# A change to a kernel

A Trainium2 kernel in raw Bass. Each change is traced through the code before it is run; then its result is given, and at the end why.

## The inputs

The reference program's inputs, by name, type and shape:

~~~text
dense_ctx: float32 [2048, 16]
ids: int32 [2048, 40]
tbl_0: float32 [12500, 32]
tbl_1: float32 [12500, 32]
tbl_2: float32 [12500, 32]
tbl_3: float32 [125000, 32]
tbl_4: float32 [1250, 32]
tbl_5: float32 [1250, 32]
tbl_6: float32 [125000, 32]
tbl_7: float32 [12500, 32]
tbl_8: float32 [1250, 32]
tbl_9: float32 [1250, 32]
tbl_10: float32 [125000, 32]
tbl_11: float32 [1250, 32]
tbl_12: float32 [1250, 32]
tbl_13: float32 [1000, 32]
tbl_14: float32 [12500, 32]
tbl_15: float32 [1000, 32]
tbl_16: float32 [1000, 32]
tbl_17: float32 [125000, 32]
tbl_18: float32 [1000, 32]
tbl_19: float32 [12500, 32]
tbl_20: float32 [1000, 32]
tbl_21: float32 [1000, 32]
tbl_22: float32 [12500, 32]
tbl_23: float32 [1000, 32]
tbl_24: float32 [12500, 32]
tbl_25: float32 [1000, 32]
tbl_26: float32 [1250, 32]
tbl_27: float32 [125000, 32]
tbl_28: float32 [12500, 32]
tbl_29: float32 [12500, 32]
tbl_30: float32 [1000, 32]
tbl_31: float32 [12500, 32]
tbl_32: float32 [12500, 32]
tbl_33: float32 [1000, 32]
tbl_34: float32 [12500, 32]
tbl_35: float32 [125000, 32]
tbl_36: float32 [1000, 32]
tbl_37: float32 [1250, 32]
tbl_38: float32 [1250, 32]
tbl_39: float32 [12500, 32]
W_top1: float32 [796, 512]
b_top1: float32 [512]
W_top2: float32 [512, 256]
b_top2: float32 [256]
W_top3: float32 [256, 1]
L0_rec_bilinear_matrices: float32 [780, 32, 32]
~~~

## The kernel

This version passes the check below.

~~~python
from contextlib import ExitStack
import concourse.bass as bass
from concourse import mybir
F32, BF16, I32 = mybir.dt.float32, mybir.dt.bfloat16, mybir.dt.int32
ALU, ACT = mybir.AluOpType, mybir.ActivationFunctionType
P = 128
BATCH, FIELDS, D, DENSE = 2048, 40, 32, 16
HID1, HID2 = 512, 256
BLK = 256
NB = BATCH // BLK
BT = BLK // P
GF = P // D
NG = FIELDS // GF
DMA = 16
def plan():
    units = []
    for G in range(NG):
        for a in range(G):
            units.append((G, a, [[(0, GF, GF * a + k)] for k in range(GF)]))
        i = GF * G
        one = [(0, 1, i + 3), (1, 2, i), (2, 3, i), (3, 4, i + 1)]
        two = [(0, 2, None), (2, 3, i + 1), (3, 4, i + 2)]
        units.append((G, G, [one, two]))
    if len(units) % 2:
        units[0:1] = [(0, 0, [c]) for c in units[0][2]]
    return units
UNITS = plan()
NU = len(UNITS)
FIRST_CHUNK = [sum(len(c) for _, _, c in UNITS[:u]) for u in range(NU + 1)]
CHUNKS = FIRST_CHUNK[NU]
LAST_UNIT_OF = [max(u for u in range(NU) if UNITS[u][0] == G) for G in range(NG)]
FIRST_UNIT_OF = [min(u for u in range(NU) if UNITS[u][0] == G) for G in range(NG)]
LAST_USE_OF = [max(u for u in range(NU) if UNITS[u][1] == g) for g in range(NG)]
SPAN = 8
ZCH = 4 * SPAN
ZT = -(-CHUNKS // ZCH)
H1T, H2T = HID1 // P, HID2 // P
HJ = H1T + H2T + 1
QUARTERS = P // D
PIECES = [8] + [32] * ((CHUNKS - 8) // 32)
PIECE_AT = [sum(PIECES[:p]) for p in range(len(PIECES) + 1)]
NP = len(PIECES)
WIDE = max(PIECES) // QUARTERS * P
assert PIECE_AT[NP] == CHUNKS and not any(n % QUARTERS for n in PIECES)
RING = 5
LAPS = NG // RING
AHEAD = 4
PRE = 3
TURN_AT = {g: FIRST_UNIT_OF[NG - 1] + 1 + 2 * g for g in range(AHEAD)}
TURN_AT |= {4: 3, 5: 7, 6: 12, 7: 18, 8: 25, 9: 33}
LATE = 6
TURN_FIRST = {g: FIRST_UNIT_OF[g] - (1 if g < LATE else 3) for g in range(1, NG)}
MLP_AT = [2, 3, 4, 5, 6, 7, 8]
def place(c):
    tile, r = divmod(c, ZCH)
    q, o = r % 4, r // 4
    return tile, q, o, o == 0, (o == SPAN - 1 or c + 4 >= CHUNKS)
class Turns:
    def __init__(self, first, last):
        self.high, self.low, self.parts, self.rows = {}, {}, {}, {}
        at = [(g, 0, TURN_FIRST[g]) for g in TURN_FIRST] if first else [(g, 0, TURN_AT[g]) for g in range(AHEAD, NG)]
        if not last:
            at += [(g, 1, TURN_AT[g]) for g in range(AHEAD)]
        for g, ahead, u in at:
            late = first and not ahead and g < LATE
            self.high[u if late else u - PRE] = (g, ahead)
            self.low[u if late else u - PRE + 1] = (g, ahead)
            self.parts[u] = (g, ahead)
            self.rows[u if late else u + 1] = (g, ahead)
def tower(nc, ids, dense, tables, m_wide, w1, b1, w2, b2, w3, out):
    ctx = ExitStack()
    with ctx:
        def sb(name, shape, dt):
            return ctx.enter_context(nc.sbuf_tensor(name, shape, dt))
        def sem(name):
            return ctx.enter_context(nc.semaphore(name))
        ident = sb("ident", [P, P], F32)
        identb = sb("identb", [P, P], BF16)
        sel = sb("sel", [P, GF * (SPAN - 1) + 32], F32)
        pass1 = sb("pass1", [P, CHUNKS, P], BF16)
        pass2 = sb("pass2", [P, CHUNKS, P], BF16)
        m_in = sb("m_in", [P, 2, WIDE], F32)
        m_parts = sb("m_parts", [P, 2, 3, WIDE], BF16)
        m_split = nc.dram_tensor("m_split", (NP, P, 3, WIDE), BF16, kind="Internal").ap()
        w1_sb = sb("w1_sb", [P, ZT, HID1], F32)
        w2_sb = sb("w2_sb", [P, H1T, HID2], F32)
        w3_sb = sb("w3_sb", [P, H2T], F32)
        b1_sb = sb("b1_sb", [P, H1T], F32)
        b2_sb = sb("b2_sb", [P, H2T], F32)
        idx_first = sb("idx_first", [P, BT, FIELDS], I32)
        idx = sb("idx", [P, LAPS, BT, FIELDS // LAPS], I32)
        rows = sb("rows", [P, RING, BT, P], F32)
        rest = sb("rest", [P, 2, BT, P], F32)
        parts = sb("parts", [P, 2, BT * GF, 4, D], BF16)
        xparts = sb("xparts", [P, FIELDS, BLK], BF16)
        xcols = sb("xcols", [P, NG, BLK], F32)
        prod = sb("prod", [P, 2, GF, BLK], F32)
        dpad = sb("dpad", [P, BT, 32], F32)
        z = sb("z", [P, ZT, BLK], F32)
        h1 = sb("h1", [P, H1T, BLK], F32)
        h2 = sb("h2", [P, H2T, BLK], F32)
        y = sb("y", [1, BLK], F32)
        Y = [ctx.enter_context(nc.psum_tensor(f"Y{k}", [P, GF, BLK], F32)) for k in range(2)]
        Z = [ctx.enter_context(nc.psum_tensor(f"Z{k}", [P, 512], F32)) for k in range(2)]
        turn = ctx.enter_context(nc.psum_tensor("turn", [P, 512], F32))
        H = ctx.enter_context(nc.psum_tensor("H", [P, 512], F32))
        turnb = turn[:, :].bitcast(BF16)
        s_zero = sem("s_zero")
        s_const = sem("s_const")
        s_idx_first = sem("s_idx_first")
        s_idx = [sem(f"s_idx{k}") for k in range(LAPS)]
        s_begun = sem("s_begun")
        s_rows = [sem(f"s_rows{k}") for k in range(RING)]
        s_hi = sem("s_hi")
        s_rest = sem("s_rest")
        s_mid = sem("s_mid")
        s_parts = sem("s_parts")
        s_turned = sem("s_turned")
        s_cols = sem("s_cols")
        s_y = sem("s_y")
        s_prod = sem("s_prod")
        s_z = sem("s_z")
        s_zs = sem("s_zs")
        s_h = sem("s_h")
        s_hs = sem("s_hs")
        s_min = [sem(f"s_min{k}") for k in range(2)]
        s_mh = sem("s_mh")
        s_mr = sem("s_mr")
        s_mm = sem("s_mm")
        s_ml = sem("s_ml")
        s_ms = [sem(f"s_ms{k}") for k in range(2)]
        s_m = [sem(f"s_m{p}") for p in range(NP)]
        s_w = sem("s_w")
        s_dense = sem("s_dense")
        s_out = sem("s_out")
        block = ctx.enter_context(nc.Block())
        def some(value):
            return not isinstance(value, int) or value > 0
        def rows_by(n, g):
            return (n * LAPS + g // RING + 1) * GF * BT * DMA
        def pieces_at(u):
            return [u + 2] if 0 <= u + 2 < NP else []
        @block.sync
        def _(sp):
            def load_idx(n, lap):
                if not isinstance(n, int):
                    for k in range(RING):
                        sp.wait_ge(s_rows[k], rows_by(n - 1, lap * RING + k))
                w = FIELDS // LAPS
                src = ids.rearrange("(n t p) f -> p n t f", t=BT, p=P)
                if isinstance(n, int):
                    src = src[:, n, :, lap * w:(lap + 1) * w]
                else:
                    src = src[:, bass.ds(n, 1), :, lap * w:(lap + 1) * w].rearrange("p n t f -> p (n t) f")
                sp.dma_start(idx[:, lap, :, :], src).then_inc(s_idx[lap], DMA)
            def load_dense(n):
                if some(n * ZT):
                    sp.wait_ge(s_z, n * ZT)
                src = dense.rearrange("(n t p) f -> p n t f", t=BT, p=P)
                if isinstance(n, int):
                    src = src[:, n, :, :]
                else:
                    src = src[:, bass.ds(n, 1), :, :].rearrange("p n t f -> p (n t) f")
                sp.dma_start(dpad[:, :, 32 - DENSE:32], src).then_inc(s_dense, DMA)
            def store(n):
                sp.wait_ge(s_hs, (n + 1) * HJ)
                dst = out.rearrange("(n b) o -> n (b o)", b=BLK)
                if isinstance(n, int):
                    dst = dst[n:n + 1, :]
                else:
                    dst = dst[bass.ds(n, 1), :]
                sp.dma_start(dst, y[:, :]).then_inc(s_out, DMA)
            sp.dma_start(idx_first[:, :, :], ids[0:BLK, :].rearrange("(t p) f -> p t f", p=P)).then_inc(s_idx_first, DMA)
            for lap in range(LAPS):
                load_idx(1, lap)
            sp.wait_ge(s_const, 1)
            def load_piece(p):
                w = PIECES[p] // QUARTERS * P
                at = PIECE_AT[p] // QUARTERS * P
                sp.dma_start(m_in[:, p % 2, 0:w], m_wide[:, at:at + w]).then_inc(s_min[p % 2], DMA)
            load_piece(0)
            load_piece(1)
            load_dense(0)
            for p in range(NP):
                w = PIECES[p] // QUARTERS * P
                sp.wait_ge(s_ml, p + 1)
                sp.dma_start(m_split[p, :, :, 0:w], m_parts[:, p % 2, :, 0:w]).then_inc(s_ms[p % 2], DMA)
                if p + 2 < NP:
                    load_piece(p + 2)
                sp.wait_ge(s_ms[p % 2], (p // 2 + 1) * DMA)
                for weights, row, part in ((pass1, 0, 0), (pass2, 0, 1), (pass1, 1, 0), (pass2, 1, 1),
                                           (pass1, 2, 0), (pass2, 2, 1), (pass1, 3, 2)):
                    dst = weights[D * row:D * (row + 1), PIECE_AT[p]:PIECE_AT[p + 1], :]
                    sp.dma_start(dst.rearrange("d (q c) n -> d q (c n)", q=QUARTERS),
                                 m_split[p, :, part, 0:w].rearrange("(q d) n -> d q n", d=D)).then_inc(s_m[p], DMA)
                if p == 3:
                    sp.dma_start(w1_sb[:, :, :], w1.rearrange("(t p) n -> p t n", p=P)).then_inc(s_w, DMA)
                    sp.dma_start(w2_sb[:, :, :], w2.rearrange("(t p) n -> p t n", p=P)).then_inc(s_w, DMA)
                    sp.dma_start(w3_sb[:, :], w3).then_inc(s_w, DMA)
                    sp.dma_start(b1_sb[:, :], b1).then_inc(s_w, DMA)
                    sp.dma_start(b2_sb[:, :], b2).then_inc(s_w, DMA)
            load_dense(1)
            with sp.Fori(0, NB - 2) as n:
                load_idx(n + 2, 0)
                store(n)
                load_idx(n + 2, 1)
                load_dense(n + 2)
            store(NB - 2)
            store(NB - 1)
            sp.wait_ge(s_out, NB * DMA)
        @block.gpsimd
        def _(pool):
            pool.memset(ident[:, :], 0.0).then_inc(s_zero, 1)
            pool.memset(identb[:, :], 0.0).then_inc(s_zero, 1)
            pool.memset(sel[:, :], 0.0).then_inc(s_zero, 1)
            pool.memset(dpad[:, :, 0:32 - DENSE], 0.0).then_inc(s_zero, 1)
            pool.wait_ge(s_zero, 4)
            for m in (ident, identb):
                pool.affine_select(out=m[:, :], in_=m[:, :], compare_op=ALU.not_equal, fill=1.0, base=0,
                                   pattern=[[-1, P]], channel_multiplier=1).then_inc(s_zero, 1)
            for s in range(GF):
                c = GF * (SPAN - 1) + s
                pool.wait_ge(s_zero, 6 + s)
                pool.memset(sel[D * s:D * (s + 1), c:c + 1], 1.0).then_inc(s_zero, 1)
            pool.wait_ge(s_zero, 6 + GF)
            pool.engine_nop().then_inc(s_const, 1)
            def gather(n):
                for lap in range(LAPS):
                    if isinstance(n, int):
                        pool.wait_ge(s_idx_first, DMA)
                    else:
                        pool.wait_ge(s_idx[lap], n * DMA)
                    for k in range(RING):
                        g = lap * RING + k
                        if some(2 * (n * NG + g - RING + 1)):
                            pool.wait_ge(s_turned, 2 * (n * NG + g - RING + 1))
                        pool.sem_inc(s_begun, 1)
                        for f in range(GF):
                            for t in range(BT):
                                at = GF * g + f if isinstance(n, int) else GF * k + f
                                which = idx_first[:, t, at:at + 1] if isinstance(n, int) else idx[:, lap, t, at:at + 1]
                                pool.indirect_dma_start(
                                    out=rows[:, k, t, D * f:D * (f + 1)], out_offset=None,
                                    in_=tables[GF * g + f],
                                    in_offset=bass.IndirectOffsetOnAxis(ap=which, axis=0),
                                ).then_inc(s_rows[k], DMA)
            gather(0)
            with pool.Fori(1, NB) as n:
                gather(n)
        @block.tensor
        def _(pe):
            def multiply(n, u, first):
                G, a, chunks = UNITS[u]
                if some(n * NU + u - 1):
                    pe.wait_ge(s_prod, n * NU + u - 1)
                pe.wait_ge(s_cols, 2 * (n * NG + a) + 1)
                for k, chunk in enumerate(chunks):
                    c = FIRST_CHUNK[u] + k
                    if first and c in PIECE_AT:
                        p = PIECE_AT.index(c)
                        pe.wait_ge(s_m[p], 7 * DMA)
                    for s0, s1, i in chunk:
                        x = xparts[:, GF * a if i is None else i, :]
                        last = pe.matmul(Y[u % 2][D * s0:D * s1, k, :], pass1[:, c, D * s0:D * s1], x,
                                         start=True, stop=i is None)
                    for s0, s1, i in chunk:
                        if i is not None:
                            last = pe.matmul(Y[u % 2][D * s0:D * s1, k, :], pass2[0:96, c, D * s0:D * s1],
                                             xparts[0:96, i, :], start=False, stop=True)
                last.then_inc(s_y, 1)
            def add_up(n, u):
                pe.wait_ge(s_prod, n * NU + u + 1)
                for k in range(len(UNITS[u][2])):
                    c = FIRST_CHUNK[u] + k
                    tile, q, o, start, stop = place(c)
                    final = tile == ZT - 1
                    bank = H if final else Z[tile % 2]
                    if c == ZCH * tile:
                        if final:
                            if some(n * HJ):
                                pe.wait_ge(s_hs, n * HJ)
                        elif tile < 2:
                            if some(n * ZT - ZT + tile + 5):
                                pe.wait_ge(s_zs, n * ZT - ZT + tile + 5)
                        else:
                            pe.wait_ge(s_zs, n * ZT + tile - 1)
                    last = pe.matmul(bank[32 * q:32 * q + 32, 0:BLK],
                                     sel[:, GF * (SPAN - 1 - o):GF * (SPAN - 1 - o) + 32],
                                     prod[:, u % 2, k, :], start=start, stop=stop)
                    if c % ZCH == ZCH - 1 or c == CHUNKS - 1:
                        last.then_inc(s_z, 1)
                    if final and q == 3 and start:
                        pe.wait_ge(s_dense, (n + 1) * DMA)
                        for t in range(BT):
                            pe.matmul(H[96:P, t * P:(t + 1) * P], dpad[:, t, :], ident[:, :],
                                      start=False, stop=False, skip_group_check=True)
            def turn_parts(n, g):
                gg = n * NG + g
                if some(2 * gg):
                    pe.wait_ge(s_cols, 2 * gg)
                pe.wait_ge(s_parts, gg + 1)
                for f in range(GF):
                    for t in range(BT):
                        last = pe.transpose(turnb[:, f * BLK + t * P:f * BLK + (t + 1) * P],
                                            parts[:, g % 2, t * GF + f, :, :].rearrange("p a d -> p (a d)"),
                                            identb[:, :])
                last.then_inc(s_turned, 1)
            def turn_rows(n, g):
                pe.wait_ge(s_cols, 2 * (n * NG + g) + 1)
                for t in range(BT):
                    last = pe.transpose(turn[:, t * P:(t + 1) * P], rows[:, g % RING, t, :], ident[:, :])
                last.then_inc(s_turned, 1)
            def mlp(n, j):
                if j == 0:
                    pe.wait_ge(s_zs, (n + 1) * ZT)
                else:
                    pe.wait_ge(s_hs, n * HJ + j)
                if j < H1T:
                    steps = [(w1_sb[:, k, j * P:(j + 1) * P], z[:, k, :]) for k in range(ZT)]
                elif j < H1T + H2T:
                    m = j - H1T
                    steps = [(w2_sb[:, k, m * P:(m + 1) * P], h1[:, k, :]) for k in range(H1T)]
                else:
                    steps = [(w3_sb[:, k:k + 1], h2[:, k, :]) for k in range(H2T)]
                for k, (w, x) in enumerate(steps):
                    last = pe.matmul(H[0:w.shape[1], 0:BLK], w, x, start=k == 0, stop=k == len(steps) - 1)
                last.then_inc(s_h, 1)
            def one_block(n, first, last):
                turns = Turns(first, last)
                for u in range(NU):
                    multiply(n, u, first)
                    if u:
                        add_up(n, u - 1)
                    elif not first:
                        add_up(n - 1, NU - 1)
                    if u in turns.parts:
                        g, ahead = turns.parts[u]
                        turn_parts(n + ahead, g)
                    if u in turns.rows:
                        g, ahead = turns.rows[u]
                        turn_rows(n + ahead, g)
                    if u in MLP_AT and not first:
                        mlp(n - 1, MLP_AT.index(u))
            pe.wait_ge(s_const, 1)
            turn_parts(0, 0)
            turn_rows(0, 0)
            one_block(0, True, False)
            pe.wait_ge(s_w, 5 * DMA)
            with pe.Fori(1, NB - 1) as n:
                one_block(n, False, False)
            one_block(NB - 1, False, True)
            add_up(NB - 1, NU - 1)
            for j in range(HJ):
                mlp(NB - 1, j)
        @block.scalar
        def _(act):
            def high(n, g):
                gg = n * NG + g
                act.wait_ge(s_rows[g % RING], rows_by(n, g))
                if some(2 * gg - 3):
                    act.wait_ge(s_turned, 2 * gg - 3)
                src = rows[:, g % RING, :, :].rearrange("p t (f d) -> p (t f) d", d=D)
                for a in (0, 3):
                    last = act.activation(parts[:, g % 2, :, a, :], src, ACT.Copy)
                last.then_inc(s_hi, 1)
            def middle(n, g):
                act.wait_ge(s_rest, n * NG + g + 1)
                act.activation(parts[:, g % 2, :, 1, :],
                               rest[:, g % 2, :, :].rearrange("p t (f d) -> p (t f) d", d=D),
                               ACT.Copy).then_inc(s_mid, 1)
            def save_parts(n, g):
                act.wait_ge(s_turned, 2 * (n * NG + g) + 1)
                if some(n * NU - NU + LAST_USE_OF[g] + 1):
                    act.wait_ge(s_y, n * NU - NU + LAST_USE_OF[g] + 1)
                act.activation(xparts[:, GF * g:GF * (g + 1), :].rearrange("p f b -> p (f b)"),
                               turnb[:, :], ACT.Copy).then_inc(s_cols, 1)
            def save_rows(n, g):
                act.wait_ge(s_turned, 2 * (n * NG + g) + 2)
                if some(n * NU - NU + LAST_UNIT_OF[g] + 1):
                    act.wait_ge(s_prod, n * NU - NU + LAST_UNIT_OF[g] + 1)
                act.activation(xcols[:, g, :], turn[:, 0:BLK], ACT.Copy).then_inc(s_cols, 1)
            def save_z(n, tile):
                act.wait_ge(s_z, n * ZT + tile + 1)
                if tile < ZT - 1:
                    if some(n * HJ - HJ + H1T):
                        act.wait_ge(s_h, n * HJ - HJ + H1T)
                bank = H if tile == ZT - 1 else Z[tile % 2]
                act.activation(z[:, tile, :], bank[:, 0:BLK], ACT.Copy).then_inc(s_zs, 1)
            def save_h(n, j):
                act.wait_ge(s_h, n * HJ + j + 1)
                if j < H1T:
                    act.activation(h1[:, j, :], H[:, 0:BLK], ACT.Relu, bias=b1_sb[:, j:j + 1]).then_inc(s_hs, 1)
                elif j < H1T + H2T:
                    m = j - H1T
                    act.activation(h2[:, m, :], H[:, 0:BLK], ACT.Relu, bias=b2_sb[:, m:m + 1]).then_inc(s_hs, 1)
                else:
                    if some(n * DMA):
                        act.wait_ge(s_out, n * DMA)
                    act.activation(y[:, :], H[0:1, 0:BLK], ACT.Copy).then_inc(s_hs, 1)
            def tiles_done(u):
                return [t for t in range(ZT) if FIRST_CHUNK[u] < min(ZCH * (t + 1), CHUNKS) <= FIRST_CHUNK[u + 1]]
            def pieces(u):
                for p in pieces_at(u):
                    w = PIECES[p] // QUARTERS * P
                    act.wait_ge(s_min[p % 2], (p // 2 + 1) * DMA)
                    if p >= 2:
                        act.wait_ge(s_ms[p % 2], p // 2 * DMA)
                    act.activation(m_parts[:, p % 2, 0, 0:w], m_in[:, p % 2, 0:w], ACT.Copy).then_inc(s_mh, 1)
                    act.wait_ge(s_mr, p + 1)
                    act.activation(m_parts[:, p % 2, 1, 0:w], m_in[:, p % 2, 0:w], ACT.Copy).then_inc(s_mm, 1)
            def one_block(n, first, last):
                turns = Turns(first, last)
                for u in range(NU):
                    if first:
                        pieces(u)
                    if u in turns.high:
                        g, ahead = turns.high[u]
                        high(n + ahead, g)
                        middle(n + ahead, g)
                    if u:
                        for t in tiles_done(u - 1):
                            save_z(n, t)
                    elif not first:
                        save_z(n - 1, ZT - 1)
                    if u in turns.parts:
                        g, ahead = turns.parts[u]
                        save_parts(n + ahead, g)
                    if u in turns.rows:
                        g, ahead = turns.rows[u]
                        save_rows(n + ahead, g)
                    if u in MLP_AT and not first:
                        save_h(n - 1, MLP_AT.index(u))
            pieces(-2)
            pieces(-1)
            high(0, 0)
            middle(0, 0)
            save_parts(0, 0)
            save_rows(0, 0)
            one_block(0, True, False)
            act.wait_ge(s_w, 5 * DMA)
            with act.Fori(1, NB - 1) as n:
                one_block(n, False, False)
            one_block(NB - 1, False, True)
            save_z(NB - 1, ZT - 1)
            for j in range(HJ):
                save_h(NB - 1, j)
        @block.vector
        def _(dve):
            def left(n, g):
                dve.wait_ge(s_hi, n * NG + g + 1)
                dve.tensor_tensor(rest[:, g % 2, :, :].rearrange("p t (f d) -> p (t f) d", d=D),
                                  rows[:, g % RING, :, :].rearrange("p t (f d) -> p (t f) d", d=D),
                                  parts[:, g % 2, :, 0, :], ALU.subtract).then_inc(s_rest, 1)
            def low(n, g):
                dve.wait_ge(s_mid, n * NG + g + 1)
                dve.tensor_tensor(parts[:, g % 2, :, 2, :],
                                  rest[:, g % 2, :, :].rearrange("p t (f d) -> p (t f) d", d=D),
                                  parts[:, g % 2, :, 1, :], ALU.subtract).then_inc(s_parts, 1)
            def products(n, u):
                G, _, chunks = UNITS[u]
                k = len(chunks)
                dve.wait_ge(s_y, n * NU + u + 1)
                dve.wait_ge(s_cols, 2 * (n * NG + G) + 2)
                dve.tensor_tensor(prod[:, u % 2, 0:k, :], Y[u % 2][:, 0:k, :],
                                  xcols[:, G:G + 1, :].to_broadcast([P, k, BLK]), ALU.mult).then_inc(s_prod, 1)
            def pieces(u):
                for p in pieces_at(u):
                    w = PIECES[p] // QUARTERS * P
                    raw = m_in[:, p % 2, 0:w]
                    dve.wait_ge(s_mh, p + 1)
                    dve.tensor_tensor(raw, raw, m_parts[:, p % 2, 0, 0:w], ALU.subtract).then_inc(s_mr, 1)
                    dve.wait_ge(s_mm, p + 1)
                    dve.tensor_tensor(m_parts[:, p % 2, 2, 0:w], raw, m_parts[:, p % 2, 1, 0:w],
                                      ALU.subtract).then_inc(s_ml, 1)
            def one_block(n, first, last):
                turns = Turns(first, last)
                for u in range(NU):
                    if first:
                        pieces(u)
                    products(n, u)
                    if u in turns.high:
                        g, ahead = turns.high[u]
                        left(n + ahead, g)
                    if u in turns.low:
                        g, ahead = turns.low[u]
                        low(n + ahead, g)
            pieces(-2)
            pieces(-1)
            left(0, 0)
            low(0, 0)
            one_block(0, True, False)
            with dve.Fori(1, NB - 1) as n:
                one_block(n, False, False)
            one_block(NB - 1, False, True)
def kernel(**inputs):
    import numpy as np
    import concourse.bacc as bacc
    from concourse.bass_utils import run_bass_kernel_spmd
    def pair(i, j):
        return i * (2 * FIELDS - i - 1) // 2 + j - i - 1
    bil = np.asarray(inputs["L0_rec_bilinear_matrices"])
    m_rows = np.zeros((D, CHUNKS, GF, D), bil.dtype)
    top1 = np.asarray(inputs["W_top1"])
    w1 = np.zeros((ZT * P, HID1), top1.dtype)
    for u, (G, _, chunks) in enumerate(UNITS):
        for k, chunk in enumerate(chunks):
            c = FIRST_CHUNK[u] + k
            tile, q, o, _, _ = place(c)
            for s0, s1, i in chunk:
                for s in range(s0, s1):
                    j = GF * G + s
                    if i is not None:
                        at = pair(min(i, j), max(i, j))
                        m_rows[:, c, s, :] = bil[at] if i < j else bil[at].T
                        w1[tile * P + 32 * q + GF * o + s] = top1[at]
    m_wide = np.concatenate([
        m_rows[:, a:b].reshape(D, QUARTERS, -1).transpose(1, 0, 2).reshape(P, -1)
        for a, b in zip(PIECE_AT, PIECE_AT[1:])], axis=1)
    pairs = FIELDS * (FIELDS - 1) // 2
    w1[ZT * P - DENSE:] = top1[pairs:]
    nc = bacc.Bacc("TRN2", target_bir_lowering=False, num_devices=1)
    arrays = {}
    def give(name, a):
        a = np.ascontiguousarray(a)
        arrays[name] = a
        return nc.dram_tensor(name, a.shape, mybir.dt.from_np(a.dtype), kind="ExternalInput").ap()
    args = [
        give("ids", inputs["ids"]), give("dense_ctx", inputs["dense_ctx"]),
        [give(f"tbl_{f}", inputs[f"tbl_{f}"]) for f in range(FIELDS)],
        give("m_wide", m_wide), give("w1", w1),
        give("b1", np.asarray(inputs["b_top1"]).reshape(H1T, P).T), give("w2", inputs["W_top2"]),
        give("b2", np.asarray(inputs["b_top2"]).reshape(H2T, P).T),
        give("w3", np.asarray(inputs["W_top3"]).reshape(H2T, P).T),
        nc.dram_tensor("out_0", (BATCH, 1), F32, kind="ExternalOutput").ap(),
    ]
    tower(nc, *args)
    r = run_bass_kernel_spmd(nc, [arrays], core_ids=[0])
    return r.results[0]["out_0"]
~~~

## The check

Each version is built for the chip and then run in the instruction-level simulator with its race detector on. The run must end, and the outputs must be finite and agree with the reference within bounds. A version can fail by a data race, a semaphore race, a deadlock, NaN or inf, wrong values, a read of memory that it has not written, or a refusal by the build. The simulator fills memory that was never written with NaN and refuses most reads of bytes that still belong to an earlier tile.

## Change 1, to the kernel above

~~~diff
--- before.py
+++ after.py
@@ -44,29 +44,23 @@
 assert PIECE_AT[NP] == CHUNKS and not any(n % QUARTERS for n in PIECES)
 RING = 5
 LAPS = NG // RING
-AHEAD = 4
-PRE = 3
-TURN_AT = {g: FIRST_UNIT_OF[NG - 1] + 1 + 2 * g for g in range(AHEAD)}
-TURN_AT |= {4: 3, 5: 7, 6: 12, 7: 18, 8: 25, 9: 33}
-LATE = 6
-TURN_FIRST = {g: FIRST_UNIT_OF[g] - (1 if g < LATE else 3) for g in range(1, NG)}
-MLP_AT = [2, 3, 4, 5, 6, 7, 8]
+LAG = 2
+PRODS = 4
+AHEAD = 5
+TURN_AT = {0: 43, 1: 46, 2: 48, 3: 50, 4: 52, 5: 1, 6: 6, 7: 11, 8: 18, 9: 26}
+TURN_FIRST = {g: FIRST_UNIT_OF[g] - (1 if g < 6 else 3) for g in range(1, NG)}
+MLP_AT = [3, 4, 5, 6, 7, 8, 9]
+STORE_AT = 10
+assert NU % PRODS == 0
 def place(c):
     tile, r = divmod(c, ZCH)
     q, o = r % 4, r // 4
     return tile, q, o, o == 0, (o == SPAN - 1 or c + 4 >= CHUNKS)
-class Turns:
-    def __init__(self, first, last):
-        self.high, self.low, self.parts, self.rows = {}, {}, {}, {}
-        at = [(g, 0, TURN_FIRST[g]) for g in TURN_FIRST] if first else [(g, 0, TURN_AT[g]) for g in range(AHEAD, NG)]
-        if not last:
-            at += [(g, 1, TURN_AT[g]) for g in range(AHEAD)]
-        for g, ahead, u in at:
-            late = first and not ahead and g < LATE
-            self.high[u if late else u - PRE] = (g, ahead)
-            self.low[u if late else u - PRE + 1] = (g, ahead)
-            self.parts[u] = (g, ahead)
-            self.rows[u if late else u + 1] = (g, ahead)
+def turns_in(first, last):
+    at = {u: (g, 0) for g, u in TURN_FIRST.items()} if first else {TURN_AT[g]: (g, 0) for g in range(AHEAD, NG)}
+    if not last:
+        at |= {TURN_AT[g]: (g, 1) for g in range(AHEAD)}
+    return at
 def tower(nc, ids, dense, tables, m_wide, w1, b1, w2, b2, w3, out):
     ctx = ExitStack()
     with ctx:
@@ -75,12 +69,12 @@
         def sem(name):
             return ctx.enter_context(nc.semaphore(name))
         ident = sb("ident", [P, P], F32)
-        identb = sb("identb", [P, P], BF16)
         sel = sb("sel", [P, GF * (SPAN - 1) + 32], F32)
         pass1 = sb("pass1", [P, CHUNKS, P], BF16)
         pass2 = sb("pass2", [P, CHUNKS, P], BF16)
         m_in = sb("m_in", [P, 2, WIDE], F32)
-        m_parts = sb("m_parts", [P, 2, 3, WIDE], BF16)
+        shared = sb("shared", [P, 3 * WIDE], F32)
+        m_parts = shared[:, :].bitcast(BF16).rearrange("p (k a n) -> p k a n", k=2, a=3)
         m_split = nc.dram_tensor("m_split", (NP, P, 3, WIDE), BF16, kind="Internal").ap()
         w1_sb = sb("w1_sb", [P, ZT, HID1], F32)
         w2_sb = sb("w2_sb", [P, H1T, HID2], F32)
@@ -90,33 +84,35 @@
         idx_first = sb("idx_first", [P, BT, FIELDS], I32)
         idx = sb("idx", [P, LAPS, BT, FIELDS // LAPS], I32)
         rows = sb("rows", [P, RING, BT, P], F32)
-        rest = sb("rest", [P, 2, BT, P], F32)
-        parts = sb("parts", [P, 2, BT * GF, 4, D], BF16)
+        rest = sb("rest", [P, 2, BLK], F32)
+        parts = sb("parts", [P, 2, 3, BLK], BF16)
+        x_split = nc.dram_tensor("x_split", (NG, P, 3, BLK), BF16, kind="Internal").ap()
         xparts = sb("xparts", [P, FIELDS, BLK], BF16)
         xcols = sb("xcols", [P, NG, BLK], F32)
-        prod = sb("prod", [P, 2, GF, BLK], F32)
+        prod = sb("prod", [P, PRODS, GF, BLK], F32)
         dpad = sb("dpad", [P, BT, 32], F32)
         z = sb("z", [P, ZT, BLK], F32)
-        h1 = sb("h1", [P, H1T, BLK], F32)
-        h2 = sb("h2", [P, H2T, BLK], F32)
+        h1 = shared[:, 0:H1T * BLK].rearrange("p (k b) -> p k b", k=H1T)
+        h2 = shared[:, H1T * BLK:(H1T + H2T) * BLK].rearrange("p (k b) -> p k b", k=H2T)
         y = sb("y", [1, BLK], F32)
         Y = [ctx.enter_context(nc.psum_tensor(f"Y{k}", [P, GF, BLK], F32)) for k in range(2)]
         Z = [ctx.enter_context(nc.psum_tensor(f"Z{k}", [P, 512], F32)) for k in range(2)]
         turn = ctx.enter_context(nc.psum_tensor("turn", [P, 512], F32))
         H = ctx.enter_context(nc.psum_tensor("H", [P, 512], F32))
-        turnb = turn[:, :].bitcast(BF16)
         s_zero = sem("s_zero")
         s_const = sem("s_const")
         s_idx_first = sem("s_idx_first")
         s_idx = [sem(f"s_idx{k}") for k in range(LAPS)]
         s_begun = sem("s_begun")
         s_rows = [sem(f"s_rows{k}") for k in range(RING)]
+        s_turned = sem("s_turned")
+        s_cols = sem("s_cols")
         s_hi = sem("s_hi")
         s_rest = sem("s_rest")
         s_mid = sem("s_mid")
         s_parts = sem("s_parts")
-        s_turned = sem("s_turned")
-        s_cols = sem("s_cols")
+        s_xs = [sem(f"s_xs{k}") for k in range(2)]
+        s_x = [sem(f"s_x{k}") for k in range(2)]
         s_y = sem("s_y")
         s_prod = sem("s_prod")
         s_z = sem("s_z")
@@ -143,7 +139,7 @@
         @block.sync
         def _(sp):
             def load_idx(n, lap):
-                if not isinstance(n, int):
+                if some(n * 1 - 1):
                     for k in range(RING):
                         sp.wait_ge(s_rows[k], rows_by(n - 1, lap * RING + k))
                 w = FIELDS // LAPS
@@ -162,6 +158,19 @@
                 else:
                     src = src[:, bass.ds(n, 1), :, :].rearrange("p n t f -> p (n t) f")
                 sp.dma_start(dpad[:, :, 32 - DENSE:32], src).then_inc(s_dense, DMA)
+            def spread(n, g):
+                gg = n * NG + g
+                sp.wait_ge(s_parts, gg + 1)
+                lap = n * (NG // 2) + g // 2
+                if some(lap):
+                    sp.wait_ge(s_x[g % 2], lap * 4 * DMA)
+                sp.dma_start(x_split[g, :, :, :], parts[:, g % 2, :, :]).then_inc(s_xs[g % 2], DMA)
+                if some(n * NU - NU + LAST_USE_OF[g] + 1):
+                    sp.wait_ge(s_y, n * NU - NU + LAST_USE_OF[g] + 1)
+                sp.wait_ge(s_xs[g % 2], (lap + 1) * DMA)
+                for row, part in enumerate((0, 1, 2, 0)):
+                    sp.dma_start(xparts[D * row:D * (row + 1), GF * g:GF * (g + 1), :],
+                                 x_split[g, :, part, :].rearrange("(f d) b -> d f b", d=D)).then_inc(s_x[g % 2], DMA)
             def store(n):
                 sp.wait_ge(s_hs, (n + 1) * HJ)
                 dst = out.rearrange("(n b) o -> n (b o)", b=BLK)
@@ -178,10 +187,7 @@
                 w = PIECES[p] // QUARTERS * P
                 at = PIECE_AT[p] // QUARTERS * P
                 sp.dma_start(m_in[:, p % 2, 0:w], m_wide[:, at:at + w]).then_inc(s_min[p % 2], DMA)
-            load_piece(0)
-            load_piece(1)
-            load_dense(0)
-            for p in range(NP):
+            def place_piece(p):
                 w = PIECES[p] // QUARTERS * P
                 sp.wait_ge(s_ml, p + 1)
                 sp.dma_start(m_split[p, :, :, 0:w], m_parts[:, p % 2, :, 0:w]).then_inc(s_ms[p % 2], DMA)
@@ -193,36 +199,51 @@
                     dst = weights[D * row:D * (row + 1), PIECE_AT[p]:PIECE_AT[p + 1], :]
                     sp.dma_start(dst.rearrange("d (q c) n -> d q (c n)", q=QUARTERS),
                                  m_split[p, :, part, 0:w].rearrange("(q d) n -> d q n", d=D)).then_inc(s_m[p], DMA)
-                if p == 3:
-                    sp.dma_start(w1_sb[:, :, :], w1.rearrange("(t p) n -> p t n", p=P)).then_inc(s_w, DMA)
-                    sp.dma_start(w2_sb[:, :, :], w2.rearrange("(t p) n -> p t n", p=P)).then_inc(s_w, DMA)
-                    sp.dma_start(w3_sb[:, :], w3).then_inc(s_w, DMA)
-                    sp.dma_start(b1_sb[:, :], b1).then_inc(s_w, DMA)
-                    sp.dma_start(b2_sb[:, :], b2).then_inc(s_w, DMA)
-            load_dense(1)
-            with sp.Fori(0, NB - 2) as n:
-                load_idx(n + 2, 0)
-                store(n)
-                load_idx(n + 2, 1)
-                load_dense(n + 2)
-            store(NB - 2)
+            def one_block(n, first, last):
+                turns = turns_in(first, last)
+                for u in range(NU):
+                    if first:
+                        for p in pieces_at(u):
+                            place_piece(p)
+                    if u in turns:
+                        g, ahead = turns[u]
+                        spread(n + ahead, g)
+                        if g in (RING, NG - 1) and not first and not last:
+                            load_idx(n + 1, g // RING if g == NG - 1 else 0)
+                    if u == LAG + 1 and not first:
+                        load_dense(n)
+                    if u == STORE_AT and not first:
+                        store(n - 1)
+            load_piece(0)
+            load_piece(1)
+            load_dense(0)
+            place_piece(0)
+            place_piece(1)
+            spread(0, 0)
+            sp.dma_start(w1_sb[:, :, :], w1.rearrange("(t p) n -> p t n", p=P)).then_inc(s_w, DMA)
+            sp.dma_start(w2_sb[:, :, :], w2.rearrange("(t p) n -> p t n", p=P)).then_inc(s_w, DMA)
+            sp.dma_start(w3_sb[:, :], w3).then_inc(s_w, DMA)
+            sp.dma_start(b1_sb[:, :], b1).then_inc(s_w, DMA)
+            sp.dma_start(b2_sb[:, :], b2).then_inc(s_w, DMA)
+            one_block(0, True, False)
+            with sp.Fori(1, NB - 1) as n:
+                one_block(n, False, False)
+            one_block(NB - 1, False, True)
             store(NB - 1)
             sp.wait_ge(s_out, NB * DMA)
         @block.gpsimd
         def _(pool):
             pool.memset(ident[:, :], 0.0).then_inc(s_zero, 1)
-            pool.memset(identb[:, :], 0.0).then_inc(s_zero, 1)
             pool.memset(sel[:, :], 0.0).then_inc(s_zero, 1)
             pool.memset(dpad[:, :, 0:32 - DENSE], 0.0).then_inc(s_zero, 1)
-            pool.wait_ge(s_zero, 4)
-            for m in (ident, identb):
-                pool.affine_select(out=m[:, :], in_=m[:, :], compare_op=ALU.not_equal, fill=1.0, base=0,
-                                   pattern=[[-1, P]], channel_multiplier=1).then_inc(s_zero, 1)
+            pool.wait_ge(s_zero, 3)
+            pool.affine_select(out=ident[:, :], in_=ident[:, :], compare_op=ALU.not_equal, fill=1.0, base=0,
+                               pattern=[[-1, P]], channel_multiplier=1).then_inc(s_zero, 1)
             for s in range(GF):
                 c = GF * (SPAN - 1) + s
-                pool.wait_ge(s_zero, 6 + s)
+                pool.wait_ge(s_zero, 4 + s)
                 pool.memset(sel[D * s:D * (s + 1), c:c + 1], 1.0).then_inc(s_zero, 1)
-            pool.wait_ge(s_zero, 6 + GF)
+            pool.wait_ge(s_zero, 4 + GF)
             pool.engine_nop().then_inc(s_const, 1)
             def gather(n):
                 for lap in range(LAPS):
@@ -232,8 +253,8 @@
                         pool.wait_ge(s_idx[lap], n * DMA)
                     for k in range(RING):
                         g = lap * RING + k
-                        if some(2 * (n * NG + g - RING + 1)):
-                            pool.wait_ge(s_turned, 2 * (n * NG + g - RING + 1))
+                        if some(n * NG + g - RING + 1):
+                            pool.wait_ge(s_turned, n * NG + g - RING + 1)
                         pool.sem_inc(s_begun, 1)
                         for f in range(GF):
                             for t in range(BT):
@@ -253,7 +274,7 @@
                 G, a, chunks = UNITS[u]
                 if some(n * NU + u - 1):
                     pe.wait_ge(s_prod, n * NU + u - 1)
-                pe.wait_ge(s_cols, 2 * (n * NG + a) + 1)
+                pe.wait_ge(s_x[a % 2], (n * (NG // 2) + a // 2 + 1) * 4 * DMA)
                 for k, chunk in enumerate(chunks):
                     c = FIRST_CHUNK[u] + k
                     if first and c in PIECE_AT:
@@ -286,7 +307,7 @@
                             pe.wait_ge(s_zs, n * ZT + tile - 1)
                     last = pe.matmul(bank[32 * q:32 * q + 32, 0:BLK],
                                      sel[:, GF * (SPAN - 1 - o):GF * (SPAN - 1 - o) + 32],
-                                     prod[:, u % 2, k, :], start=start, stop=stop)
+                                     prod[:, u % PRODS, k, :], start=start, stop=stop)
                     if c % ZCH == ZCH - 1 or c == CHUNKS - 1:
                         last.then_inc(s_z, 1)
                     if final and q == 3 and start:
@@ -294,19 +315,10 @@
                         for t in range(BT):
                             pe.matmul(H[96:P, t * P:(t + 1) * P], dpad[:, t, :], ident[:, :],
                                       start=False, stop=False, skip_group_check=True)
-            def turn_parts(n, g):
-                gg = n * NG + g
-                if some(2 * gg):
-                    pe.wait_ge(s_cols, 2 * gg)
-                pe.wait_ge(s_parts, gg + 1)
-                for f in range(GF):
-                    for t in range(BT):
-                        last = pe.transpose(turnb[:, f * BLK + t * P:f * BLK + (t + 1) * P],
-                                            parts[:, g % 2, t * GF + f, :, :].rearrange("p a d -> p (a d)"),
-                                            identb[:, :])
-                last.then_inc(s_turned, 1)
             def turn_rows(n, g):
-                pe.wait_ge(s_cols, 2 * (n * NG + g) + 1)
+                if some(n * NG + g):
+                    pe.wait_ge(s_cols, n * NG + g)
+                pe.wait_ge(s_rows[g % RING], rows_by(n, g))
                 for t in range(BT):
                     last = pe.transpose(turn[:, t * P:(t + 1) * P], rows[:, g % RING, t, :], ident[:, :])
                 last.then_inc(s_turned, 1)
@@ -326,59 +338,45 @@
                     last = pe.matmul(H[0:w.shape[1], 0:BLK], w, x, start=k == 0, stop=k == len(steps) - 1)
                 last.then_inc(s_h, 1)
             def one_block(n, first, last):
-                turns = Turns(first, last)
+                turns = turns_in(first, last)
                 for u in range(NU):
                     multiply(n, u, first)
-                    if u:
-                        add_up(n, u - 1)
+                    if u >= LAG:
+                        add_up(n, u - LAG)
                     elif not first:
-                        add_up(n - 1, NU - 1)
-                    if u in turns.parts:
-                        g, ahead = turns.parts[u]
-                        turn_parts(n + ahead, g)
-                    if u in turns.rows:
-                        g, ahead = turns.rows[u]
+                        add_up(n - 1, NU + u - LAG)
+                    if u in turns:
+                        g, ahead = turns[u]
                         turn_rows(n + ahead, g)
                     if u in MLP_AT and not first:
                         mlp(n - 1, MLP_AT.index(u))
             pe.wait_ge(s_const, 1)
-            turn_parts(0, 0)
             turn_rows(0, 0)
             one_block(0, True, False)
             pe.wait_ge(s_w, 5 * DMA)
             with pe.Fori(1, NB - 1) as n:
                 one_block(n, False, False)
             one_block(NB - 1, False, True)
-            add_up(NB - 1, NU - 1)
+            for u in range(NU - LAG, NU):
+                add_up(NB - 1, u)
             for j in range(HJ):
                 mlp(NB - 1, j)
         @block.scalar
         def _(act):
-            def high(n, g):
-                gg = n * NG + g
-                act.wait_ge(s_rows[g % RING], rows_by(n, g))
-                if some(2 * gg - 3):
-                    act.wait_ge(s_turned, 2 * gg - 3)
-                src = rows[:, g % RING, :, :].rearrange("p t (f d) -> p (t f) d", d=D)
-                for a in (0, 3):
-                    last = act.activation(parts[:, g % 2, :, a, :], src, ACT.Copy)
-                last.then_inc(s_hi, 1)
-            def middle(n, g):
-                act.wait_ge(s_rest, n * NG + g + 1)
-                act.activation(parts[:, g % 2, :, 1, :],
-                               rest[:, g % 2, :, :].rearrange("p t (f d) -> p (t f) d", d=D),
-                               ACT.Copy).then_inc(s_mid, 1)
-            def save_parts(n, g):
-                act.wait_ge(s_turned, 2 * (n * NG + g) + 1)
-                if some(n * NU - NU + LAST_USE_OF[g] + 1):
-                    act.wait_ge(s_y, n * NU - NU + LAST_USE_OF[g] + 1)
-                act.activation(xparts[:, GF * g:GF * (g + 1), :].rearrange("p f b -> p (f b)"),
-                               turnb[:, :], ACT.Copy).then_inc(s_cols, 1)
             def save_rows(n, g):
-                act.wait_ge(s_turned, 2 * (n * NG + g) + 2)
+                act.wait_ge(s_turned, n * NG + g + 1)
                 if some(n * NU - NU + LAST_UNIT_OF[g] + 1):
                     act.wait_ge(s_prod, n * NU - NU + LAST_UNIT_OF[g] + 1)
                 act.activation(xcols[:, g, :], turn[:, 0:BLK], ACT.Copy).then_inc(s_cols, 1)
+            def high(n, g):
+                act.wait_ge(s_cols, n * NG + g + 1)
+                lap = n * (NG // 2) + g // 2
+                if some(lap):
+                    act.wait_ge(s_xs[g % 2], lap * DMA)
+                act.activation(parts[:, g % 2, 0, :], xcols[:, g, :], ACT.Copy).then_inc(s_hi, 1)
+            def middle(n, g):
+                act.wait_ge(s_rest, n * NG + g + 1)
+                act.activation(parts[:, g % 2, 1, :], rest[:, g % 2, :], ACT.Copy).then_inc(s_mid, 1)
             def save_z(n, tile):
                 act.wait_ge(s_z, n * ZT + tile + 1)
                 if tile < ZT - 1:
@@ -409,33 +407,30 @@
                     act.wait_ge(s_mr, p + 1)
                     act.activation(m_parts[:, p % 2, 1, 0:w], m_in[:, p % 2, 0:w], ACT.Copy).then_inc(s_mm, 1)
             def one_block(n, first, last):
-                turns = Turns(first, last)
+                turns = turns_in(first, last)
                 for u in range(NU):
                     if first:
                         pieces(u)
-                    if u in turns.high:
-                        g, ahead = turns.high[u]
-                        high(n + ahead, g)
+                    if u - 1 in turns:
+                        g, ahead = turns[u - 1]
                         middle(n + ahead, g)
-                    if u:
-                        for t in tiles_done(u - 1):
+                    if u >= LAG:
+                        for t in tiles_done(u - LAG):
                             save_z(n, t)
                     elif not first:
-                        save_z(n - 1, ZT - 1)
-                    if u in turns.parts:
-                        g, ahead = turns.parts[u]
-                        save_parts(n + ahead, g)
-                    if u in turns.rows:
-                        g, ahead = turns.rows[u]
+                        for t in tiles_done(NU + u - LAG):
+                            save_z(n - 1, t)
+                    if u in turns:
+                        g, ahead = turns[u]
                         save_rows(n + ahead, g)
+                        high(n + ahead, g)
                     if u in MLP_AT and not first:
                         save_h(n - 1, MLP_AT.index(u))
             pieces(-2)
             pieces(-1)
+            save_rows(0, 0)
             high(0, 0)
             middle(0, 0)
-            save_parts(0, 0)
-            save_rows(0, 0)
             one_block(0, True, False)
             act.wait_ge(s_w, 5 * DMA)
             with act.Fori(1, NB - 1) as n:
@@ -448,20 +443,18 @@
         def _(dve):
             def left(n, g):
                 dve.wait_ge(s_hi, n * NG + g + 1)
-                dve.tensor_tensor(rest[:, g % 2, :, :].rearrange("p t (f d) -> p (t f) d", d=D),
-                                  rows[:, g % RING, :, :].rearrange("p t (f d) -> p (t f) d", d=D),
-                                  parts[:, g % 2, :, 0, :], ALU.subtract).then_inc(s_rest, 1)
+                dve.tensor_tensor(rest[:, g % 2, :], xcols[:, g, :], parts[:, g % 2, 0, :],
+                                  ALU.subtract).then_inc(s_rest, 1)
             def low(n, g):
                 dve.wait_ge(s_mid, n * NG + g + 1)
-                dve.tensor_tensor(parts[:, g % 2, :, 2, :],
-                                  rest[:, g % 2, :, :].rearrange("p t (f d) -> p (t f) d", d=D),
-                                  parts[:, g % 2, :, 1, :], ALU.subtract).then_inc(s_parts, 1)
+                dve.tensor_tensor(parts[:, g % 2, 2, :], rest[:, g % 2, :], parts[:, g % 2, 1, :],
+                                  ALU.subtract).then_inc(s_parts, 1)
             def products(n, u):
                 G, _, chunks = UNITS[u]
                 k = len(chunks)
                 dve.wait_ge(s_y, n * NU + u + 1)
-                dve.wait_ge(s_cols, 2 * (n * NG + G) + 2)
-                dve.tensor_tensor(prod[:, u % 2, 0:k, :], Y[u % 2][:, 0:k, :],
+                dve.wait_ge(s_cols, n * NG + G + 1)
+                dve.tensor_tensor(prod[:, u % PRODS, 0:k, :], Y[u % 2][:, 0:k, :],
                                   xcols[:, G:G + 1, :].to_broadcast([P, k, BLK]), ALU.mult).then_inc(s_prod, 1)
             def pieces(u):
                 for p in pieces_at(u):
@@ -473,17 +466,17 @@
                     dve.tensor_tensor(m_parts[:, p % 2, 2, 0:w], raw, m_parts[:, p % 2, 1, 0:w],
                                       ALU.subtract).then_inc(s_ml, 1)
             def one_block(n, first, last):
-                turns = Turns(first, last)
+                turns = turns_in(first, last)
                 for u in range(NU):
                     if first:
                         pieces(u)
                     products(n, u)
-                    if u in turns.high:
-                        g, ahead = turns.high[u]
+                    if u - 1 in turns:
+                        g, ahead = turns[u - 1]
+                        low(n + ahead, g)
+                    if u in turns:
+                        g, ahead = turns[u]
                         left(n + ahead, g)
-                    if u in turns.low:
-                        g, ahead = turns.low[u]
-                        low(n + ahead, g)
             pieces(-2)
             pieces(-1)
             left(0, 0)
~~~

### Trace

1. The diff, in order.
 - Constants: `LAG = 2`, `PRODS = 4`, `AHEAD = 5`, new `TURN_AT`, `TURN_FIRST`, `MLP_AT`, `STORE_AT`. `turns_in` returns one dict keyed by unit, replacing class `Turns`.
 - SBUF: `identb` goes; `m_parts`, `h1`, `h2` become views of `shared`; `rest`, `parts` are reshaped; `prod` gets four slots. DRAM `x_split` is new, `turnb` goes.
 - Semaphores: `s_xs[2]`, `s_x[2]` are new; `s_turned`, `s_cols` now count one per group.
 - SP: `spread` is new; `place_piece`, `load_idx`, `load_dense`, `store` move into `one_block`.
 - Pool: the identb setup goes, `s_zero` counts drop by two, the ring wait is rescaled.
 - PE: `multiply` waits on `s_x`; `turn_parts` goes; `turn_rows` waits on `s_cols` and `s_rows`; `add_up` lags by two units.
 - ACT and DVE: the split into parts now works from `xcols`, after `save_rows`.

2. Constants. Ten groups give sum(G+1) = 55 units; 55 is odd, so `units[0:1]` becomes two and NU = 56. `NU % PRODS` is 0. FIRST_UNIT_OF = 0, 2, 4, 7, 11, 16, 22, 29, 37, 46. CHUNKS = 200, ZT = 7, NP = 7, WIDE = 1024, HJ = 7.

3. Space, bytes per partition.
 - ident 512, sel 240, pass1 and pass2 102400, m_in 8192, shared 12288: 123632.
 - w1 14336, w2 4096, w3/b1/b2 32: 142096.
 - idx_first and idx 640, rows 5120, rest 2048, parts 3072: 152976.
 - xparts 20480, xcols 10240, prod 16384: 200080.
 - dpad 256, z 7168, y 1024: 208528.
 The Trainium skill's SBUF page gives about 208 KiB usable, about 212,800 bytes. It fits by about 4,300. PSUM is unchanged.

4. Views and operands. `shared` holds 3072 fp32, which is 6144 bf16 = 2*3*1024 for `m_parts`. `h1` takes 1024 fp32 and `h2` 512, inside it. The `xparts` destination `[32, 4, 256]` matches the DRAM source `d f b`, with partitions in dim 0. The new ACT and DVE operands are SBUF tiles starting at partition 0. All legal.

5. Does `shared` let h1 overwrite a live m_parts? `save_h` first runs in block 1, behind PE work that waited on every `s_m[p]` in block 0; SP issues those DMAs only after `sp.wait_ge(s_ms[p % 2], (p // 2 + 1) * DMA)`. Closed.

6. Pool counts: three memsets, one affine_select gives 4, then `4 + s` up to 8. This agrees with `4 + GF`.

7. First block, opening. SP runs `place_piece(0)`, `place_piece(1)`, `spread(0, 0)`. ACT and DVE split pieces 0 and 1, then group 0 through `s_cols`=1, `s_hi`, `s_rest`, `s_mid`, `s_parts`=1. `spread` adds four DMAs, 64, to `s_x[0]`; `multiply(0, 0)` waits for 64. Met.

8. Do pieces and spreads block each other early? SP at u=1 runs `place_piece(3)` and then `spread(0, 1)`, needing `s_parts` 2, which `low` gives at u=2 after piece 4. Piece 4 was loaded inside `place_piece(2)`, SP's u=0. Piece 6 is loaded in `place_piece(4)`, SP u=2, right after that spread. `spread(0, 2)` at u=3 needs `low` at u=4, after piece 6. No cycle.

9. `prod` reuse: `products(u)` writes slot u%4, last read by `add_up(u-4)`, which PE runs at step u-2, before `multiply(u)`. The wait `s_y >= u+1` covers it, since the Trainium skill's TensorE page says matmuls start and complete in program order. Closed. `Y[u % 2]` is held by `s_prod >= u-1`.

10. `parts`, `rest` and `turn`: `high` waits on `s_xs[g % 2]` for the store two groups earlier; DVE's `low` waited on `s_mid` before the next same-parity `left`; `turn_rows` waits on `s_cols` for the previous group's copy. Closed.

11. Turn schedule in block 0: are the dict keys distinct? From TURN_FIRST: 1→1, 2→3, 3→6, 4→10, 5→15, 6→19, 7→26, 8→34, and 9→46-3 = 43. Since `last` is False, `at |= {TURN_AT[g]: (g, 1) for g in range(AHEAD)}` adds keys 43, 46, 48, 50, 52. Key 43 is in both: `TURN_AT` has `0: 43`. The `|=` replaces `(9, 0)` with `(0, 1)`. Group 9 of block 0 is never turned. The old class kept `at` as a list, with ahead turns starting at unit 47, so nothing was lost there.

12. Is group 9 turned anywhere else in block 0? Explicit calls before the block cover only group 0: `turn_rows(0, 0)`, `save_rows(0, 0)`, `high(0, 0)`, `middle(0, 0)`, `left(0, 0)`, `low(0, 0)`, `spread(0, 0)`. Every engine's `one_block` takes its turns from the same `turns_in(True, False)`. No other site exists.

13. Counts up to unit 42: groups 0 to 8 are turned, so `s_turned` = 9 and `s_cols` = 9. At u=43 PE finds `(0, 1)` and calls `turn_rows(1, 0)`. Its line `pe.wait_ge(s_cols, n * NG + g)` needs 1*10+0 = 10. Only ACT's `save_rows` increments `s_cols`, and its next call is `save_rows(1, 0)`, which waits for `s_turned >= 11`, or nine plus two. PE increments `s_turned` only after its own wait. PE and ACT wait on each other for ever.

14. Do the others get past it? DVE at u=43 enters `left(1, 0)`, waiting for `s_hi >= 11`, from ACT behind the stuck wait. SP at u=43 enters `spread(1, 0)`, waiting for `s_parts >= 11`. Even without that wait, `products(0, 46)` would need `s_cols >= 10`. Pool's `gather(1)` also halts once `s_turned` stays at 9. Nothing frees the stop.

15. Could something fail before unit 43? Remaining block-0 turns arrive in time: group 5 at 15 before unit 16, group 6 at 19 before 22, group 8 at 34 before 37. Each `spread` is at the turn unit, and a group's own x is needed only in its diagonal unit. `s_turned` ring waits in Pool, g-4 for block 0, cover the only reader of `rows`, PE. `Z` banks wait on `s_zs >= tile - 1`, and ACT saves in the same step as `add_up(u - LAG)`. No earlier fault shows.

16. Later blocks, briefly: steady keys 1, 6, 11, 18, 26, 43, 46, 48, 50, 52 are distinct, so only the first block loses a turn. `load_idx` serves blocks 2 to 7 after the initial load of block 1.

17. Weighing: the key collision at 43 is certain on every schedule and stops the run before any output is stored; no race, refusal or uninitialised read was found ahead of it. The forecast is a deadlock in block 0 at unit 43, with PE waiting for `s_cols` 10 while ACT waits for `s_turned` 11.

Verdict before the run: it deadlocks (chance of passing: 2 in 100).

### Result

The version deadlocked.

~~~text
DeadlockException: Deadlock detected!
simulate(): machine quiescent with 6 timeline(s) still parked — deadlock:
  Core 0: PE waits for ACT, ACT waits for PE.
  The program has branches, so an instruction said to be still to come may never run.
  Core 0: PE is stuck at I-1834 (EventSemaphore, just before kernel.py:323): s_cols (Sem112) is 9 and must be >= 10. ACT I-4325 (Activation, kernel.py:370) would add 1, but comes 1 instruction after I-4324, where ACT is stuck; 19 more instructions would add to it.
  Core 0: ACT is stuck at I-4324 (EventSemaphore, just before kernel.py:370): s_turned (Sem111) is 9 and must be >= 11. PE I-1836 (Matmult, kernel.py:323) would add 1, but comes 2 instructions after I-1834, where PE is stuck; 19 more instructions would add to it.
  Core 0: PL is stuck at I-958 (EventSemaphore, just before kernel.py:263): s_turned (Sem111) is 9 and must be >= 10. PE I-1836 (Matmult, kernel.py:323) would add 1, but comes 2 instructions after I-1834, where PE is stuck; 19 more instructions would add to it.
  Core 0: DVE is stuck at I-4891 (TensorTensor, kernel.py:446): s_hi (Sem113) is 9 and must be >= 11. ACT I-4328 (Activation, kernel.py:376) would add 1, but comes 3 instructions after I-4324, where ACT is stuck; 19 more instructions would add to it.
  Core 0: SP is stuck at I-210 (EventSemaphore, just before kernel.py:167): s_parts (Sem116) is 9 and must be >= 11. DVE I-4896 (TensorTensor, kernel.py:450) would add 1, but comes 3 instructions after I-4891, where DVE is stuck; 19 more instructions would add to it.
~~~

## Trying a fix

Steps 11 to 13 found it: key 43 holds both `(9, 0)` and `(0, 1)`, so `s_cols` stays 9 against PE's 10, and `s_turned` stays 9 against ACT's 11. The repair must give group 0's ahead turn its own unit, after group 9's.

~~~diff
--- before.py
+++ after.py
@@ -48,5 +48,5 @@
 PRODS = 4
 AHEAD = 5
-TURN_AT = {0: 43, 1: 46, 2: 48, 3: 50, 4: 52, 5: 1, 6: 6, 7: 11, 8: 18, 9: 26}
+TURN_AT = {0: 44, 1: 46, 2: 48, 3: 50, 4: 52, 5: 1, 6: 6, 7: 11, 8: 18, 9: 26}
 TURN_FIRST = {g: FIRST_UNIT_OF[g] - (1 if g < 6 else 3) for g in range(1, NG)}
 MLP_AT = [3, 4, 5, 6, 7, 8, 9]
~~~

Unit 43 now turns group 9 and raises `s_cols` to 10; unit 44 turns the next block's group 0. `middle(0, 9)` and `low(0, 9)` still precede that group's `high` and `left`. `spread(1, 0)` waits for `s_y` 47, which PE reaches at unit 46 without it. No space or count changes. The remaining risk is a fault in the loop blocks that the deadlock hid; none was found in their waits. Chance of passing: 88 in 100.

The patched version passed the check.

The run confirms that the version with unit 44 completes the check in the simulator; it was not run on a chip. The patch cures the fault and gives up one unit of lead for the next block's group 0. The cause's "key 43 holds both" is false: after `|=` it holds only `(0, 1)`. By the code, an earlier unit for group 9 in `TURN_FIRST` would also part the two keys. The pass does not guard later retimings of either table.

## Why change 1 failed

In one schedule keyed by unit, every turn needs a unit of its own, because `at |= {TURN_AT[g]: (g, 1) for g in range(AHEAD)}` replaces an entry without notice. The old `Turns` also ended in dicts keyed by unit. Its protection was the spacing: group 9 turned at 43 and the next block's group 0 at 47.

The turn is missing from the instruction streams themselves, so by the code a chip would wait for ever too; that was not run.

The trace in hindsight. The forecast of the deadlock was right. Step 11 decided it by listing the keys and seeing 43 twice; steps 12 to 14 followed it to the waits that the message reports.

Step 15 is false at "a group's own x is needed only in its diagonal unit". `multiply` reads `xparts` of group `a`, and `UNITS` pairs each `a` with every later group too, so that unit is only the first need. In step 1, "`s_zero` counts drop by two" does not hold for the first wait, which drops by one, from 4 to 3; the later ones drop by two.

The patched version's pass supports the closings on space, `shared`, `prod` and the early SP order in that simulator, as those lines are unchanged in it. No second fault showed.

To carry over. When a list of scheduled events becomes a dict keyed by time slot, compute every key of each merged set, for the first, steady and last block, and check that none coincide, since a merge drops the earlier entry silently.
